# A change to a kernel

A Trainium2 kernel in raw Bass. Each change is traced through the code before it is run; then its result is given, and at the end why.

## The inputs

From the reference program:

~~~python
kernel_name = 'mk_flamingo_gated_d1_seqx_r8_3ce19a'
~~~

The reference program's inputs, by name, type and shape:

~~~text
x: float32 [64, 64, 128]
ctx_1024: float32 [64, 64, 128]
mask_Bx1xS2_if1: int32 [64, 1, 64]
g_xattn: float32 [1]
g_ffn: float32 [1]
L0_xattn_Wq: float32 [128, 128]
L0_xattn_bq: float32 [128]
L0_xattn_Wk: float32 [128, 128]
L0_xattn_bk: float32 [128]
L0_xattn_Wv: float32 [128, 128]
L0_xattn_bv: float32 [128]
L0_xattn_Wo: float32 [128, 128]
L0_xattn_bo: float32 [128]
L0_ffn_W1: float32 [8, 128, 512]
L0_ffn_b1: float32 [8, 512]
L0_ffn_W2: float32 [8, 512, 128]
L0_ffn_b2: float32 [8, 128]
L0_ffn_Wr: float32 [128, 8]
L0_ffn_br: float32 [8]
~~~

## The kernel

This version passes the check below. Parts that the changes do not touch are left out, as marked.

~~~python
import math
from contextlib import ExitStack
import numpy as np
import concourse.bass as bass
from concourse import mybir
F32 = mybir.dt.float32
F16 = mybir.dt.float16
I32 = mybir.dt.int32
ALU = mybir.AluOpType
ACT = mybir.ActivationFunctionType
AX = mybir.AxisListType
P = 128
B, S, D = 64, 64, 128
H, HD = 16, 8
T = B * S // P
NE, FF = 8, 512
FC = FF // P
NS = T + NE - 1
NA = 4
STK = 32
ROW_MAX, ROW_MASK = 24, 25
# ... lines 22 to 27 left out
RING = 4
C_ID, C_SEL, C_COS, C_SIN = 0, 128, 256, 512
C_IOTA, C_REV, C_TILE, C_PART, C_ONE, C_POW, C_EPS, NCF = 768, 896, 904, 936, 937, 953, 954, 955
K_ID, K_TRI, K_ONE, K_EXP, NCH = 0, 128, 256, 384, 384 + NE * P
def constants():
# ... lines 33 to 37 left out
    half = HD // 2
# ... lines 39 to 42 left out
    s = np.stack([-sin, sin], axis=-1).reshape(S, HD)
    f[:, C_COS:C_COS + 2 * D] = np.tile(c, (P // S, 2 * H))
    f[:, C_SIN:C_SIN + 2 * D] = np.tile(s, (P // S, 2 * H))
# ... lines 46 to 49 left out
    f[:, C_ONE:C_ONE + H] = 1
# ... lines 51 to 58 left out
        e[32 + i, i, :] = 1
    return f, h
def wait(eng, sem, n):
# ... lines 62 to 67 stand in the diff
    with stack:
        def sb(name, shape, dt=F32):
            return stack.enter_context(nc.sbuf_tensor(name, shape, dt))
        def sem(name):
            return stack.enter_context(nc.semaphore(name))
        cf = sb("cf", [P, NCF])
        ch = sb("ch", [P, NCH], F16)
        ident = cf[:, C_ID:C_ID + P]
        sel = cf[:, C_SEL:C_SEL + P]
        cos_t = cf[:, C_COS:C_COS + 2 * D]
        sin_t = cf[:, C_SIN:C_SIN + 2 * D]
        iota = cf[:, C_IOTA:C_IOTA + P]
        power = cf[:, C_POW:C_POW + 1]
        eps = cf[:, C_EPS:C_EPS + 1]
        ident_h = ch[:, K_ID:K_ID + P]
        tri_h = ch[:, K_TRI:K_TRI + P]
# ... lines 84 to 92 stand in the diff
        bv_bc = sb("bv_bc", [P, D])
        bo_col = sb("bo_col", [P, 1])
        c_tmp = sb("c_tmp", [P, D])
# ... lines 96 to 102 left out
        mask_f = sb("mask_f", [P, T])
        mask_b = sb("mask_b", [P, T])
        wr_f = sb("wr_f", [P, NE])
        wr_h = sb("wr_h", [P, 2, NE], F16)
        br_bc = sb("br_bc", [P, NE])
        w1_f = sb("w1_f", [P, 2, FF])
        w1_h = sb("w1_h", [P, NE, FF], F16)
        w1_l = sb("w1_l", [P, NE, FF], F16)
        w2_f = sb("w2_f", [P, NE, FC, D])
        b1_f = sb("b1_f", [P, FF])
        b1_h = sb("b1_h", [P, FF], F16)
        b2_f = sb("b2_f", [P, D])
        b2_h = sb("b2_h", [P, D], F16)
# ... lines 116 to 121 left out
        z = sb("z", [P, 2, D])
        zcT = sb("zcT", [P, 2, 2, D])
# ... lines 124 to 141 stand in the diff
        st6b = sb("st6b", [P, 2, 6])
        mvb = sb("mvb", [P, 2, 2])
        rstdb = sb("rstdb", [P, 2, 1])
        z2 = sb("z2", [P, 2, D])
        z2T = sb("z2T", [P, 2, 2, P], F16)
# ... lines 147 to 152 left out
        gate_h = sb("gate_h", [P, 2, T], F16)
# ... lines 154 to 157 left out
        oh = sb("oh", [P, T, NE], F16)
# ... lines 159 to 166 left out
        place = sb("place", [P, T, P], F16)
        pay = sb("pay", [P, T, 4, NS], F16)
        tile_h = sb("tile_h", [P, T], F16)
# ... lines 170 to 177 left out
        got_h = got[:, :, :].bitcast(F16)
        gT = sb("gT", [P, 2, 2, P], F16)
        hT = sb("hT", [P, 2, FC, P])
        fin = sb("fin", [P, RING, D])
        ps = [stack.enter_context(nc.psum_tensor(f"ps{i}", [P, 1024], F32)) for i in range(4)]
        bank = [ps[i // 2][:, 512 * (i % 2):512 * (i % 2) + 512] for i in range(8)]
        def f_ps_T(par):
            return bank[par][:, 0:P].bitcast(F16)
        ps_st = ps[0]
        ps_s = ps[1]
# ... lines 188 to 222 stand in the diff
        (f_idx, f_T, f_Tev, f_h, f_gelu, f_y, f_x2, f_fin, f_zero) = (sem(n) for n in (
            "ffn_index", "ffn_transposed", "ffn_copied", "ffn_hidden", "ffn_gelu", "ffn_y", "ffn_x2", "ffn_final",
            "ffn_zeroed"))
        f_got = [sem(f"ffn_gathered{i}") for i in range(RING)]
        f_st = [sem(f"ffn_scattered{i}") for i in range(RING)]
# ... lines 228 to 236 left out
        def tile_of(a, t):
            return a[:, bass.ds(t, 1), :].rearrange("p o n -> p (o n)")
        LAST_LAG = 7
        PRO = 8
        def pipeline(eng, step):
# ... lines 242 to 248 left out
        def stage(i, it, lag, u):
            looped = not isinstance(it, int)
            t0 = i - lag
            on_ = looped or 0 <= t0 < T
            rnd = u + t0 // RING if looped else t0 // RING
            return on_, it - lag, t0 % RING, t0 % 2, rnd
# ... lines 255 to 272 left out
        def _(sp):
            sp.dma_start(cf[:, :], const_f).then_inc(s_const, 16)
            sp.dma_start(x_all[:, 0:4, :], x_d[:, 0:4, :]).then_inc(s_x0, 16)
            sp.dma_start(ch[:, :], const_h).then_inc(s_const, 16)
            for n, w in enumerate((Wq, Wk, Wv, Wo)):
                sp.dma_start(w_nat[:, n, :], w).then_inc(s_wts, 16)
            sp.dma_start(mask_i[:, :], mask.rearrange("(t b) o s -> t (b o s)", b=2)).then_inc(s_wts, 16)
            sp.dma_start(bias_qk[:, 0:D], vec(bq).partition_broadcast(P)).then_inc(s_wts, 16)
            sp.dma_start(bias_qk[:, D:2 * D], vec(bk).partition_broadcast(P)).then_inc(s_wts, 16)
            sp.dma_start(bv_bc[:, :], vec(bv).partition_broadcast(P)).then_inc(s_wts, 16)
            sp.dma_start(bo_col[:, :], bo.rearrange("(p o) -> p o", o=1)).then_inc(s_wts, 16)
            sp.dma_start(gates[:, 0:1], vec(g_x).partition_broadcast(P)).then_inc(s_wts, 16)
            sp.dma_start(gates[:, 1:2], vec(g_f).partition_broadcast(P)).then_inc(s_wts, 16)
            sp.dma_start(wr_f[:, :], Wr).then_inc(s_wts, 16)
            sp.dma_start(br_bc[:, :], vec(br).partition_broadcast(P)).then_inc(s_wts, 16)
            sp.wait_ge(s_z0, 2)
            for r in (0, 32):
                sp.dma_start(b1_f[r:r + NE, :], b1).then_inc(s_bld, 16)
                sp.dma_start(b2_f[r:r + NE, :], b2).then_inc(s_bld, 16)
            sp.dma_start(x_all[:, 4:T, :], x_d[:, 4:T, :]).then_inc(s_x1, 16)
            def step(i, it, u):
# ... lines 294 to 311 stand in the diff
                    wait(sp, st_done, t - RING + 1)
                    for g in range(4):
                        r = slice(STK * g, STK * g + STK)
                        sp.dma_start(kbd[r, s, g // 2, :, g % 2, :],
                                     kT[r, par, :, :].rearrange("p a (b k) -> p (a b) k", b=2)).then_inc(kbd_ld[s], 16)
# ... lines 317 to 322 stand in the diff
            for s in range(RING):
                sp.wait_ge(row_st[s], 16 * T // RING)
        @block.gpsimd
        def _(pool):
            pool.memset(kbd[:, :, :, :, :, :], 0.0).then_inc(s_init, 1)
            pool.wait_ge(s_const, 32)
            pool.wait_ge(s_wts, 16 * 13)
            pool.tensor_tensor(bias_rot[:, :], bias_qk[:, :], cos_t, ALU.mult).then_inc(rope1, 1)
            pool.tensor_tensor(paired(bias_tmp[:, :]), swapped(bias_qk[:, :]), paired(sin_t), ALU.mult).then_inc(rope2, 1)
            pool.wait_ge(rope1, 1)
# ... lines 333 to 339 stand in the diff
                on_, t, s, par, rnd = stage(i, it, 0, u)
                if on_:
                    pool.wait_ge(bn_a, t + 1)
                    pool.tensor_tensor(rvar[:, par, 0:1], mv[:, par, 1:2], eps, ALU.add).then_inc(rv1, 1)
                    pool.wait_ge(rv1, t + 1)
                    pool.tensor_tensor(rstd[:, par, :], rvar[:, par, 0:1], power, ALU.pow).then_inc(rs1, 1)
                on_, t, s, par, rnd = stage(i, it, 5, u)
                if on_:
# ... lines 348 to 353 stand in the diff
                    wait(pool, hi_done, 2 * t - 2)
                    wait(pool, lo_done, 2 * t - 2)
                    pool.tensor_tensor(rot[:, par, :], qk[:, par, :], cos_t, ALU.mult).then_inc(rope1, 1)
                    pool.tensor_tensor(paired(rot_s[:, par, :]), swapped(qk[:, par, :]), paired(sin_t),
                                       ALU.mult).then_inc(rope2, 1)
                    pool.wait_ge(rope2, t + 2)
                    pool.tensor_tensor(rot[:, par, :], rot[:, par, :], rot_s[:, par, :], ALU.add).then_inc(rope3, 1)
                    pool.wait_ge(rope3, t + 2)
                    pool.tensor_tensor(rot[:, par, :], rot[:, par, :], bias_rot[:, :], ALU.add).then_inc(rope_done, 1)
                on_, t, s, par, rnd = stage(i, it, 5, u)
                if on_:
                    pool.wait_ge(bn2_a, t + 1)
                    pool.tensor_tensor(rvar[:, par, 1:2], mvb[:, par, 1:2], eps, ALU.add).then_inc(rv2, 1)
                    pool.wait_ge(rv2, t + 1)
                    pool.tensor_tensor(rstdb[:, par, :], rvar[:, par, 1:2], power, ALU.pow).then_inc(rs2, 1)
                on_, t, s, par, rnd = stage(i, it, 1, u)
                if on_:
# ... lines 371 to 379 stand in the diff
            for s in range(RING):
                pool.wait_ge(row_st[s], 16 * T // RING)
            def ffn(i, it, u):
                on_, t, s, par, rnd = fstage(i, it, 0, u)
                if on_:
# ... lines 385 to 390 stand in the diff
                        bounds_check=B * S - 1, oob_is_err=False).then_inc(f_got[s], 16)
# ... lines 392 to 397 stand in the diff
                        bounds_check=B * S - 1, oob_is_err=False).then_inc(f_st[s], 16)
            ffn_pipeline(pool, ffn)
            for s in range(RING):
                pool.wait_ge(f_st[s], 16 * len(range(s, NS, RING)))
        @block.scalar
# ... lines 403 to 417 stand in the diff
                if on_:
# ... lines 419 to 428 stand in the diff
                    act.wait_ge(s_w1ld[it % 2], 16 * (it // 2 + 1))
                    act.activation(w1_h[:, it, :], w1_f[:, it % 2, :], ACT.Copy, scale=W1_SCALE).then_inc(s_w1hi, 1)
                on_, t, s, par, rnd = stage(i, it, 1, u)
                if on_:
                    act.wait_ge(proj_done, t + 1)
                    wait(act, rope_done, t - 1)
                    act.activation(qk[:, par, :], ps_proj[:, 0:2 * D], ACT.Copy).then_inc(qk_ev, 1)
# ... lines 436 to 442 stand in the diff
                    wait(act, pv_done, t - RING + 1)
                    v_ps = ps_proj[:, 2 * D:3 * D].rearrange("p (j hh d) -> p j hh d", hh=2, d=HD)
                    for b in range(2):
                        for hh in range(2):
                            act.activation(vx[64 * hh:64 * hh + 64, s, b, :, 16 * hh:16 * hh + HD],
                                           v_ps[64 * b:64 * b + 64, :, hh, :], ACT.Copy).then_inc(v_ev, 1)
                on_, t, s, par, rnd = stage(i, it, 4, u)
                if on_:
                    act.wait_ge(st_done, t + 1)
# ... lines 452 to 457 stand in the diff
                    wait(act, lg_done, t - 1)
                    act.activation(z2T[:, par, :, :].rearrange("p a n -> p (a n)"), ps_z2, ACT.Copy).then_inc(z2T_ev, 1)
# ... lines 460 to 462 left out
            def ffn(i, it, u):
                on_, t, s, par, rnd = fstage(i, it, 2, u)
                if on_:
                    act.wait_ge(f_T, t + 1)
                    wait(act, f_h, t - 1)
                    act.activation(gT[:, par, :, :].rearrange("p a n -> p (a n)"), f_ps_T(par), ACT.Copy).then_inc(f_Tev, 1)
                on_, t, s, par, rnd = fstage(i, it, 3, u)
                if on_:
                    act.wait_ge(f_h, t + 1)
                    wait(act, f_y, t - 1)
                    act.activation(hT[:, par, :, :].rearrange("p c n -> p (c n)"), bank[2 + par], ACT.Gelu,
                                   scale=1.0 / W1_SCALE).then_inc(f_gelu, 1)
            ffn_pipeline(act, ffn)
        @block.tensor
# ... lines 477 to 493 stand in the diff
                    pe.wait_ge(z_rdy, t + 1)
                    pe.wait_ge(ctx_ld[s], rnd * 16 + 16)
                    wait(pe, zcT_ev, t)
                    wait(pe, z2T_ev, t - 5)
                    pe.transpose(ps_zc[:, 0:D], z[:, par, :], ident)
                    pe.transpose(ps_zc[:, D:2 * D], ctx_sb[:, s, :], ident).then_inc(zcT_done, 1)
                on_, t, s, par, rnd = stage(i, it, 4, u)
# ... lines 501 to 518 stand in the diff
                    pe.wait_ge(zcT_ev, t + 1)
                    wait(pe, v_ev, t * 4)
                    wait(pe, lg_ev, t - 6)
                    pe.matmul(ps_proj[:, 0:D], zcT[:, par, 0, :], wT[:, 0, :], start=True, stop=True)
                    pe.matmul(ps_proj[:, D:3 * D], zcT[:, par, 1, :], wT[:, 1:3, :].rearrange("p a n -> p (a n)"),
                              start=True, stop=True).then_inc(proj_done, 1)
                on_, t, s, par, rnd = stage(i, it, 5, u)
                if on_:
# ... lines 527 to 533 stand in the diff
                            c = (j // 4) * P + b * S
                            mm = pe.matmul(ps_o[r:r + 32, c:c + S], vx[:, s, b, j, :], pr[:, par, b, j, :],
                                           start=True, stop=True)
# ... lines 537 to 575 stand in the diff
                    wait(pe, z2T_ev, t)
                    pe.wait_ge(zcT_ev, t + 6 if not isinstance(t, int) else min(t + 6, T))
                    for n in range(2):
                        mm = pe.transpose(ps_z2[:, P * n:P * n + P], row_h[:, s, (2 + n) * D:(3 + n) * D], ident_h)
                    mm.then_inc(z2T_done, 1)
                on_, t, s, par, rnd = stage(i, it, 7, u)
                if on_:
                    pe.wait_ge(z2T_ev, t + 1)
                    pe.wait_ge(s_wrs, 2)
                    wait(pe, v_ev, t * 4 + 28 if not isinstance(t, int) else min(t * 4 + 28, 4 * T))
# ... lines 586 to 592 left out
            pe.matmul(bank[0][:, 0:T * NE], tri_h, ohf, start=True, stop=True)
            pe.matmul(bank[1][:, 0:T * NE], ones_h, ohf, start=True, stop=True).then_inc(r_pe, 1)
            pe.wait_ge(r_pay, 6)
            for t in range(T):
                mm = pe.matmul(bank[2][:, 0:4 * NS], place[:, t, :], pay[:, t, :, :].rearrange("p c n -> p (c n)"),
                               start=(t == 0), stop=(t == T - 1))
            mm.then_inc(r_pe, 1)
# ... lines 600 to 605 left out
            def ffn(i, it, u):
                on_, t, s, par, rnd = fstage(i, it, 2, u)
                if on_:
                    pe.wait_ge(f_got[s], rnd * 16 + 16)
                    wait(pe, f_Tev, t - 1)
                    for n in range(2):
                        mm = pe.transpose(f_ps_T(par)[:, P * n:P * n + P], got_h[:, s, (2 + n) * D:(3 + n) * D], ident_h)
                    mm.then_inc(f_T, 1)
                on_, t, s, par, rnd = fstage(i, it, 3, u)
                if on_:
# ... lines 616 to 618 left out
                    for c in range(FC):
                        o = bank[2 + par][:, P * c:P * c + P]
                        w_h = w1_h[:, bass.ds(e, 1), P * c:P * c + P].rearrange("p o n -> p (o n)")
                        w_l = w1_l[:, bass.ds(e, 1), P * c:P * c + P].rearrange("p o n -> p (o n)")
                        one = exp_h[:, bass.ds(e, 1), :].rearrange("p o n -> p (o n)")
# ... lines 624 to 626 left out
                        mm = pe.matmul(o, w_l, gT[:, par, 0, :], start=False, stop=True)
                    mm.then_inc(f_h, 1)
                on_, t, s, par, rnd = fstage(i, it, 4, u)
                if on_:
# ... lines 631 to 633 left out
                    o = bank[4 + par][:, 0:D]
                    one = exp_h[:, bass.ds(e, 1), :].rearrange("p o n -> p (o n)")
                    pe.matmul(o, one, b2_h[:, :], start=True, stop=False)
                    for c in range(FC):
                        mm = pe.matmul(o, hT[:, par, c, :], w2_f[:, bass.ds(e, 1), c, :].rearrange("p o n -> p (o n)"),
                                       start=False, stop=(c == FC - 1))
                    mm.then_inc(f_y, 1)
            ffn_pipeline(pe, ffn)
        @block.vector
# ... lines 643 to 660 stand in the diff
            dve.tensor_tensor(c_tmp[:, :], w_nat[:, 3, :], bv_bc[:, :], ALU.mult).then_inc(s_prep, 1)
            dve.wait_ge(s_prep, 1)
            dve.tensor_reduce(c_col[:, 0:1], c_tmp[:, :], AX.X, ALU.add).then_inc(s_prep, 1)
            dve.wait_ge(s_prep, 2)
            dve.wait_ge(s_tg, 1)
            dve.tensor_scalar(c_col[:, 1:2], c_col[:, 0:1], bo_col[:, :], tg[:, 0:1], ALU.add, ALU.mult).then_inc(s_prep, 1)
            dve.wait_ge(s_prep, 3)
            dve.tensor_scalar(c_bc[:, :], ones_h, c_col[:, 1:2], None, ALU.mult).then_inc(s_prep, 1)
            dve.tensor_copy(wr_h[:, 0, :], wr_f[:, :]).then_inc(s_wrs, 1)
            dve.wait_ge(s_wrs, 1)
            dve.tensor_tensor(wr_h[:, 1, :], wr_f[:, :], wr_h[:, 0, :], ALU.subtract).then_inc(s_wrs, 1)
            dve.wait_ge(s_bld, 64)
            dve.tensor_scalar(b1_h[:, :], b1_f[:, :], W1_SCALE, None, ALU.mult).then_inc(s_bh, 1)
            dve.tensor_copy(b2_h[:, :], b2_f[:, :]).then_inc(s_bh, 1)
            dve.wait_ge(s_bh, 2)
            lo = slice(32, 32 + NE)
# ... lines 677 to 683 stand in the diff
            def ring_wait(sems, t, u, back, per):
                i_, it_ = t
                looped = not isinstance(it_, int)
                t0 = i_ - back
                if looped or t0 >= 0:
                    n = (u + t0 // RING if looped else t0 // RING) + 1
                    dve.wait_ge(sems[t0 % RING], n * per)
            def step(i, it, u):
                on_, t, s, par, rnd = stage(i, it, 0, u)
                if on_:
                    if isinstance(it, int) and it == 4:
# ... lines 695 to 706 stand in the diff
                    ring_wait(kbd_ld, (i - 2, it), u, 2, 64)
                    dve.tensor_copy(kT[:, par, :, :].rearrange("p a n -> p (a n)"), ps_stk[:, NA * P:2 * NA * P]
                                    ).then_inc(k_ev, 1)
                on_, t, s, par, rnd = stage(i, it, 0, u)
                if on_:
                    dve.wait_ge(rs1, t + 1)
                    wait(dve, zcT_done, t - 1)
                    dve.tensor_scalar(z[:, par, :], tile_of(x_all, t), mv[:, par, 0:1], rstd[:, par, :],
                                      ALU.subtract, ALU.mult).then_inc(z_rdy, 1)
                if isinstance(it, int) and it < NE:
                    dve.wait_ge(s_w1hi, it + 1)
                    dve.scalar_tensor_tensor(out=w1_l[:, it, :], in0=w1_f[:, it % 2, :], scalar=W1_SCALE,
# ... lines 719 to 738 stand in the diff
                    dve.wait_ge(xg_done, t + 1)
                    wait(dve, row_st[s], rnd * 16)
                    wait(dve, z2T_done, t - RING + 1)
                    dve.scalar_tensor_tensor(out=row[:, s, 0:D], in0=ps_op, scalar=tg[:, 0:1], in1=xg[:, par, :],
                                             op0=ALU.mult, op1=ALU.add).then_inc(x2_done, 1)
# ... lines 744 to 776 stand in the diff
                    dve.tensor_tensor(tile_of(logit, t), ps_lg, br_bc[:, :], ALU.add).then_inc(lg_ev, 1)
            pipeline(dve, step)
# ... lines 779 to 783 left out
            def bc(a, n):
                return a.rearrange("p (t o) -> p t o", o=1).broadcast_to([P, T, n])
            def over_t(a, n):
                return a.rearrange("p (o n) -> p o n", o=1).broadcast_to([P, T, n])
# ... lines 788 to 791 left out
            dve.tensor_tensor(ldif[:, :, :], logit[:, :, :], bc(lmax[:, :], NE), ALU.subtract).then_inc(r_dif, 1)
            then(dve.tensor_tensor(eq[:, :, :], logit[:, :, :], bc(lmax[:, :], NE), ALU.is_equal))
            then(dve.tensor_tensor(cand[:, :, :], eq[:, :, :], over_t(cf[:, C_REV:C_REV + NE], NE), ALU.mult))
# ... lines 795 to 836 left out
            for c, v in ((1, tile_h[:, :]), (2, gate_h[:, 0, :]), (3, gate_h[:, 1, :])):
                dve.tensor_tensor(pay[:, :, c, :], pay[:, :, 0, :], bc(v, NS), ALU.mult).then_inc(r_pay, 1)
# ... lines 839 to 841 left out
            then(dve.tensor_tensor(te_c[:, :, :],
                                   cf[0:1, C_IOTA:C_IOTA + NS].rearrange("p (n o) -> p n o", o=1).broadcast_to([1, NS, NE - 1]),
                                   base[0:1, 1, 5:4 + NE].rearrange("p (o n) -> p o n", o=1).broadcast_to([1, NS, NE - 1]),
# ... lines 845 to 848 left out
            got_ps = bank[2][:, 0:4 * NS].rearrange("p (c n) -> p c n", c=4)
            then(dve.tensor_copy(idx[:, 0, :], got_ps[:, 0, :]))
            then(dve.tensor_scalar(idx[:, 1, :], idx[:, 0, :], 0.0, OUT_OF_RANGE, ALU.is_equal, ALU.mult))
            then(dve.scalar_tensor_tensor(out=idx[:, 2, :], in0=got_ps[:, 1, :], scalar=float(P), in1=idx[:, 1, :],
                                          op0=ALU.mult, op1=ALU.add))
# ... lines 854 to 857 left out
            then(dve.tensor_scalar(slot_gate[:, 0, :], slot_gate[:, 1, :], tg[:, 1:2], None, ALU.mult))
            dve.memset(got[:, :, :], 0.0).then_inc(f_zero, 1)
            dve.engine_nop().then_inc(r_tiles, 1)
            def ffn(i, it, u):
                on_, t, s, par, rnd = fstage(i, it, 0, u)
# ... lines 863 to 873 stand in the diff
                if on_:
                    dve.wait_ge(f_y, t + 1)
                    dve.wait_ge(f_x2, t + 1)
                    dve.scalar_tensor_tensor(out=fin[:, s, :], in0=bank[4 + par][:, 0:D],
                                             scalar=slot_gate[:, 0, bass.ds(t, 1)], in1=fin[:, s, :],
                                             op0=ALU.mult, op1=ALU.add).then_inc(f_fin, 1)
# ... lines 880 to 883 left out
def kernel(**inputs):
# ... lines 885 to 893 left out
    rows = nc.dram_tensor("rows", (B * S, ROW), F32, kind="Internal").ap()
# ... lines 895 to 898 left out
~~~

## The check

Each version is built for the chip and then run in the instruction-level simulator with its race detector on. The run must end, and the outputs must be finite and agree with the reference within bounds. A version can fail by a data race, a semaphore race, a deadlock, NaN or inf, wrong values, a read of memory that it has not written, or a refusal by the build. The simulator fills memory that was never written with NaN and refuses most reads of bytes that still belong to an earlier tile.

## Change 1, to the kernel above

~~~diff
--- before.py
+++ after.py
@@ -62,6 +62,8 @@
     if isinstance(n, int) and n <= 0:
         return
     eng.wait_ge(sem, n)
+def alone(eng, passed):
+    eng.sem_inc(passed, 1)
 def build(nc, x, ctx_in, mask, g_x, g_f, Wq, bq, Wk, bk, Wv, bv, Wo, bo, W1, b1, W2, b2, Wr, br,
           const_f, const_h, rows, out):
     stack = ExitStack()
@@ -84,9 +86,7 @@
         ones_h = ch[:, K_ONE:K_ONE + P]
         exp_h = ch[:, K_EXP:].rearrange("p (e n) -> p e n", e=NE)
         w_nat = sb("w_nat", [P, 4, D])
-        wo_pad = sb("wo_pad", [P, H, 16])
-        wT = sb("wT", [P, 3, D])
-        woT = sb("woT", [P, 2, D])
+        wT = sb("wT", [P, 4, D])
         bias_qk = sb("bias_qk", [P, 2 * D])
         bias_rot = sb("bias_rot", [P, 2 * D])
         bias_tmp = sb("bias_tmp", [P, 2 * D])
@@ -124,18 +124,19 @@
         qk = sb("qk", [P, 2, 2 * D])
         rot = sb("rot", [P, 2, 2 * D])
         rot_s = sb("rot_s", [P, 2, 2 * D])
-        stk = sb("stk", [P, 2, 2, H, STK], F16)
+        stq = sb("stq", [P, RING, H, STK], F16)
+        stk = sb("stk", [P, 2, H, STK], F16)
         kT = sb("kT", [P, 2, NA, P], F16)
         qT = sb("qT", [P, RING, NA, P], F16)
+        q2T = sb("q2T", [P, 2, NA, P], F16)
         kbd = sb("kbd", [P, RING, 2, 2 * NA, 2, S], F16)
         vx = sb("vx", [P, RING, 2, 8, 32])
         mx = sb("mx", [P, 2, H])
-        nm = sb("nm", [P, 2, H], F16)
-        nmT = sb("nmT", [H, 2, P], F16)
         pr = sb("pr", [P, 2, 2, 8, S])
         oT = sb("oT", [P, 2, 2, P])
-        rden = sb("rden", [P, 2, 2, P])
-        on = sb("on", [P, 2, 2, P])
+        rden = sb("rden", [P, 2, H])
+        on = sb("on", [P, 2, D])
+        onT = sb("onT", [P, 2, P])
         xg = sb("xg", [P, 2, D])
         row = sb("row", [P, RING, ROW])
         row_h = row[:, :, :].bitcast(F16)
@@ -188,35 +189,36 @@
         ps_zc = bank[4][:, 0:2 * D]
         ps_z2 = bank[4][:, 256:384].bitcast(F16)
         ps_stk = bank[5].bitcast(F16)
-        ps_den = bank[5][:, 0:2 * P]
+        ps_oT = bank[5][:, 0:2 * P]
+        ps_onT = bank[5][:, 256:256 + P]
         ps_proj = bank[6][:, 0:3 * D]
         ps_lg = bank[6][:, 384:384 + NE]
-        ps_mT = bank[7][0:H, 0:64].bitcast(F16)
-        ps_o = bank[7][:, 64:64 + 2 * P]
-        ps_op = bank[7][:, 320:320 + D]
+        ps_q2 = bank[7][:, 0:2 * P].bitcast(F16)
+        ps_o = bank[7][:, 256:256 + 2 * P]
+        ps_op = bank[7][:, 0:D]
         s_const, s_wts, s_x0, s_x1, s_w1hi, s_w1lo, s_w2ld, s_bld = (sem(n) for n in (
             "const_loaded", "weights_loaded", "x_first_loaded", "x_loaded", "w1_hi_made", "w1_lo_made", "w2_loaded",
             "expert_biases_loaded"))
         s_w1ld = [sem(f"w1_loaded{i}") for i in range(2)]
         s_z0, s_wrs, s_bh, s_mb = sem("zeroed"), sem("router_split"), sem("expert_biases_split"), sem("mask_bias_made")
-        s_init, s_wop, s_mn, s_prep, s_setT, s_setE, s_tg = (sem(n) for n in (
-            "buffers_zeroed", "wo_padded", "mask_ready", "setup_steps", "setup_transposed", "setup_copied", "gates_ready"))
+        s_init, s_mn, s_prep, s_setT, s_setE, s_tg = (sem(n) for n in (
+            "buffers_zeroed", "mask_ready", "setup_steps", "setup_transposed", "setup_copied", "gates_ready"))
         ctx_ld = [sem(f"ctx_loaded{i}") for i in range(RING)]
         kbd_ld = [sem(f"kbd_loaded{i}") for i in range(RING)]
-        max_ld = [sem(f"max_loaded{i}") for i in range(RING)]
         row_st = [sem(f"row_stored{i}") for i in range(RING)]
         (bn_s, bn_a, rs1, z_rdy, zcT_done, zcT_ev, proj_done, qk_ev, v_ev, rope1, rope2, rope3, rope_done,
-         hi_done, lo_done, stk_done, k_ev, q_ev, s_done, mx_done, nm_done, mT_done, mT_ev, st_done, p_rdy,
-         pv_done, o_ev, den_done, rden_done, on_done, op_done, xg_done, x2_done, bn2_s, bn2_a, rs2, z2_done,
+         hi_done, lo_done, stk_done, k_ev, q_ev, s_done, mx_done, nm_done, q2_done, q2_ev, st_done, p_rdy,
+         pv_done, o_ev, oT_done, rden_done, on_done, onT_done, onT_ev, op_done, xg_done, x2_done, bn2_s, bn2_a, rs2, z2_done,
          zh_done, zl_done, z2T_done, z2T_ev, lg_done, lg_ev) = (sem(n) for n in (
              "stats", "mean_var", "rstd_made", "z_made", "zc_transposed", "zc_copied", "projected", "qk_copied",
              "v_copied", "rope_cos", "rope_sin", "rope_sum", "rope_made", "hi_made", "lo_made",
              "stacks_transposed", "k_copied", "q_copied", "scores_made", "max_made", "negmax_made",
-             "max_transposed", "max_copied", "scoresT_made", "probs_made", "pv_made", "o_copied",
-             "den_made", "rden_made", "o_normalised", "attn_projected", "xg_made", "x2_made", "stats2",
+             "q2_transposed", "q2_copied", "scoresT_made", "probs_made", "pv_made", "o_copied",
+             "o_transposed", "rden_made", "o_normalised", "on_transposed", "on_copied", "attn_projected", "xg_made", "x2_made", "stats2",
              "mean_var2", "rstd2_made", "z2_made", "z2_hi_made", "z2_lo_made", "z2_transposed", "z2_copied",
              "logits_made", "logits_copied"))
-        rv1, rv2 = sem("var_eps"), sem("var_eps2")
+        sp_passed, pool_passed, dve_passed = sem("sp_passed"), sem("pool_passed"), sem("dve_passed")
+        rv1, rv2, mrow = sem("var_eps"), sem("var_eps2"), sem("max_row_cleared")
         km_done, kb_done, f_io = sem("keys_masked"), sem("mask_rows_made"), sem("ffn_index_out")
         r_dif, r_oh, r_pay = sem("route_differences"), sem("route_onehot"), sem("route_payload")
         r_step, r_exp, r_pe, r_tiles = (sem(n) for n in ("route_step", "route_exp", "route_products", "route_tiles"))
@@ -294,18 +296,13 @@
                 on_, t, s, par, rnd = stage(i, it, 0, u)
                 if on_:
                     wait(sp, zcT_done, t - RING + 1)
+                    alone(sp, sp_passed)
                     sp.dma_start(ctx_sb[:, s, :], ctx_d[bass.ds(t, 1), :, :].rearrange("o p d -> (o p) d")
                                  ).then_inc(ctx_ld[s], 16)
                 if isinstance(it, int) and it < NE:
                     wait(sp, s_w1lo, it - 1)
                     sp.dma_start(w1_f[:, it % 2, :], W1[it]).then_inc(s_w1ld[it % 2], 16)
                     sp.dma_start(w2_f[:, it, :, :], W2[it].rearrange("(c p) d -> p c d", p=P)).then_inc(s_w2ld, 16)
-                on_, t, s, par, rnd = stage(i, it, 4, u)
-                if on_:
-                    sp.wait_ge(mT_ev, t + 1)
-                    for a in range(NA):
-                        sp.dma_start(qT[ROW_MAX:P:STK, s, a, :], nmT[4 * a:4 * a + 4, par, :]
-                                     ).then_inc(max_ld[s], 16)
                 on_, t, s, par, rnd = stage(i, it, 2, u)
                 if on_:
                     sp.wait_ge(k_ev, t + 1)
@@ -317,6 +314,7 @@
                 on_, t, s, par, rnd = stage(i, it, 6, u)
                 if on_:
                     sp.wait_ge(zl_done, t + 1)
+                    alone(sp, sp_passed)
                     sp.dma_start(rows_d[bass.ds(t, 1), :, :].rearrange("o p n -> (o p) n"), row[:, s, :]
                                  ).then_inc(row_st[s], 16)
             pipeline(sp, step)
@@ -333,7 +331,7 @@
             pool.wait_ge(rope2, 1)
             pool.tensor_tensor(bias_rot[:, :], bias_rot[:, :], bias_tmp[:, :], ALU.add).then_inc(rope3, 1)
             pool.wait_ge(rope3, 1)
-            pool.wait_ge(s_setE, 7)
+            pool.wait_ge(s_setE, 6)
             pool.wait_ge(s_x0, 16)
             pool.wait_ge(s_x1, 16)
             def step(i, it, u):
@@ -348,6 +346,10 @@
                     wait(pool, x2_done, t - 1)
                     pool.tensor_tensor(xg[:, par, :], tile_of(x_all, t), attn_c[:, :], ALU.add).then_inc(xg_done, 1)
                 on_, t, s, par, rnd = stage(i, it, 1, u)
+                if on_:
+                    wait(pool, q2_done, t - RING + 1)
+                    alone(pool, pool_passed)
+                    pool.memset(stq[:, s, :, ROW_MAX:ROW_MAX + 1], 0.0).then_inc(mrow, 1)
                 if on_:
                     pool.wait_ge(qk_ev, t + 1)
                     pool.wait_ge(rope1, t + 1)
@@ -371,9 +373,9 @@
                     pool.wait_ge(hi_done, 2 * t + 2)
                     q_f = rot[:, par, 0:D].rearrange("p (h d) -> p h d", d=HD)
                     k_f = rot[:, par, D:2 * D].rearrange("p (h d) -> p h d", d=HD)
-                    pool.tensor_tensor(stk[:, par, 0, :, 16:24], q_f, stk[:, par, 0, :, 0:8], ALU.subtract
+                    pool.tensor_tensor(stq[:, s, :, 16:24], q_f, stq[:, s, :, 0:8], ALU.subtract
                                        ).then_inc(lo_done, 1)
-                    pool.tensor_tensor(stk[:, par, 1, :, 8:16], k_f, stk[:, par, 1, :, 0:8], ALU.subtract
+                    pool.tensor_tensor(stk[:, par, :, 8:16], k_f, stk[:, par, :, 0:8], ALU.subtract
                                        ).then_inc(lo_done, 1)
             pipeline(pool, step)
             pool.wait_ge(f_zero, 1)
@@ -385,6 +387,7 @@
                     pool.wait_ge(f_idx, t + 1)
                     wait(pool, f_x2, t - RING + 1)
                     wait(pool, f_T, t - RING + 1)
+                    alone(pool, pool_passed)
                     pool.indirect_dma_start(
                         out=got[:, s, :], out_offset=None, in_=rows,
                         in_offset=bass.IndirectOffsetOnAxis(ap=idx_s[:, s:s + 1], axis=0),
@@ -392,6 +395,7 @@
                 on_, t, s, par, rnd = fstage(i, it, 4, u)
                 if on_:
                     pool.wait_ge(f_fin, t + 1)
+                    alone(pool, pool_passed)
                     pool.indirect_dma_start(
                         out=out_d, out_offset=bass.IndirectOffsetOnAxis(ap=idx_o[:, s:s + 1], axis=0),
                         in_=fin[:, s, :], in_offset=None,
@@ -403,15 +407,12 @@
         def _(act):
             act.wait_ge(s_wts, 16 * 13)
             act.activation(tg[:, :], gates[:, :], ACT.Tanh).then_inc(s_tg, 1)
-            for n in range(3):
+            for n in range(4):
                 act.wait_ge(s_setT, n + 1)
                 act.activation(wT[:, n, :], bank[n][:, 0:D], ACT.Copy).then_inc(s_setE, 1)
-            for n in range(2):
-                act.wait_ge(s_setT, n + 4)
-                act.activation(woT[:, n, :], bank[3 + n][:, 0:D], ACT.Copy).then_inc(s_setE, 1)
+            act.wait_ge(s_setT, 5)
+            act.activation(mask_f[:, :], bank[5][:, 0:T], ACT.Copy).then_inc(s_setE, 1)
             act.wait_ge(s_setT, 6)
-            act.activation(mask_f[:, :], bank[5][:, 0:T], ACT.Copy).then_inc(s_setE, 1)
-            act.wait_ge(s_setT, 7)
             act.activation(attn_c[:, :], bank[6][:, 0:D], ACT.Copy).then_inc(s_setE, 1)
             def step(i, it, u):
                 on_, t, s, par, rnd = stage(i, it, 1, u)
@@ -419,10 +420,15 @@
                     act.wait_ge(zcT_done, t + 1)
                     wait(act, proj_done, t - 1)
                     act.activation(zcT[:, par, :, :].rearrange("p a n -> p (a n)"), ps_zc, ACT.Copy).then_inc(zcT_ev, 1)
+                on_, t, s, par, rnd = stage(i, it, 4, u)
+                if on_:
+                    act.wait_ge(q2_done, t + 1)
+                    wait(act, st_done, t - 1)
+                    act.activation(q2T[:, par, :, :].rearrange("p a n -> p (a n)"), ps_q2, ACT.Copy).then_inc(q2_ev, 1)
                 on_, t, s, par, rnd = stage(i, it, 2, u)
                 if on_:
                     act.wait_ge(k_ev, t + 1)
-                    wait(act, st_done, t - RING + 1)
+                    wait(act, s_done, t - RING + 1)
                     act.activation(qT[:, s, :, :].rearrange("p a n -> p (a n)"), ps_stk[:, 0:NA * P], ACT.Copy
                                    ).then_inc(q_ev, 1)
                 if isinstance(it, int) and it < NE:
@@ -436,7 +442,7 @@
                 on_, t, s, par, rnd = stage(i, it, 5, u)
                 if on_:
                     act.wait_ge(pv_done, t + 1)
-                    wait(act, on_done, t - 1)
+                    wait(act, oT_done, t - 1)
                     act.activation(oT[:, par, :, :].rearrange("p a n -> p (a n)"), ps_o, ACT.Copy).then_inc(o_ev, 1)
                 on_, t, s, par, rnd = stage(i, it, 1, u)
                 if on_:
@@ -452,6 +458,11 @@
                     wait(act, pv_done, t - 1)
                     act.activation(pr[:, par, :, :, :].rearrange("p b j q -> p (b j q)"), ps_st[:, :], ACT.Exp,
                                    scale=SCALE).then_inc(p_rdy, 1)
+                on_, t, s, par, rnd = stage(i, it, 5, u)
+                if on_:
+                    act.wait_ge(onT_done, t + 1)
+                    wait(act, op_done, t - 1)
+                    act.activation(onT[:, par, :], ps_onT, ACT.Copy).then_inc(onT_ev, 1)
                 on_, t, s, par, rnd = stage(i, it, 6, u)
                 if on_:
                     act.wait_ge(z2T_done, t + 1)
@@ -477,17 +488,13 @@
         def _(pe):
             pe.wait_ge(s_const, 32)
             pe.wait_ge(s_wts, 16 * 13)
-            for n in range(3):
+            for n in range(4):
                 pe.transpose(bank[n][:, 0:D], w_nat[:, n, :], ident).then_inc(s_setT, 1)
-            pe.wait_ge(s_wop, 2)
-            for n in range(2):
-                pe.transpose(bank[3 + n][:, 0:D], wo_pad[:, 8 * n:8 * n + 8, :].rearrange("p h c -> p (h c)"), ident
-                             ).then_inc(s_setT, 1)
             pe.wait_ge(s_mn, 2)
             pe.transpose(bank[5][:, 0:T], mask_n[:, :], cf[0:T, C_ID:C_ID + T]).then_inc(s_setT, 1)
             pe.wait_ge(s_prep, 4)
             pe.matmul(bank[6][:, 0:D], c_bc[:, :], ident, start=True, stop=True).then_inc(s_setT, 1)
-            pe.wait_ge(s_setE, 7)
+            pe.wait_ge(s_setE, 6)
             def step(i, it, u):
                 on_, t, s, par, rnd = stage(i, it, 1, u)
                 if on_:
@@ -501,18 +508,23 @@
                 if on_:
                     pe.wait_ge(nm_done, t + 1)
                     wait(pe, x2_done, t - 1)
-                    pe.transpose(ps_mT, nm[:, par, :], ident_h).then_inc(mT_done, 1)
+                    for a in range(NA):
+                        mm = pe.transpose(ps_q2[:, P * a:P * a + P],
+                                          stq[:, s, 4 * a:4 * a + 4, :].rearrange("p h r -> p (h r)"), ident_h)
+                    mm.then_inc(q2_done, 1)
                 on_, t, s, par, rnd = stage(i, it, 2, u)
                 if on_:
                     pe.wait_ge(lo_done, 2 * t + 2)
                     pe.wait_ge(hi_done, 2 * t + 2)
-                    wait(pe, rden_done, t - 3)
+                    wait(pe, onT_ev, t - 3)
+                    pe.wait_ge(mrow, t + 1)
                     wait(pe, q_ev, t)
                     for w in range(2):
                         for a in range(NA):
                             c = (w * NA + a) * P
+                            src = stk[:, par, :, :] if w else stq[:, s, :, :]
                             mm = pe.transpose(ps_stk[:, c:c + P],
-                                              stk[:, par, w, 4 * a:4 * a + 4, :].rearrange("p h r -> p (h r)"), ident_h)
+                                              src[:, 4 * a:4 * a + 4, :].rearrange("p h r -> p (h r)"), ident_h)
                     mm.then_inc(stk_done, 1)
                 on_, t, s, par, rnd = stage(i, it, 1, u)
                 if on_:
@@ -527,7 +539,7 @@
                     pe.wait_ge(p_rdy, t + 1)
                     pe.wait_ge(v_ev, t * 4 + 4)
                     wait(pe, x2_done, t)
-                    wait(pe, mT_ev, t + 2 if not isinstance(t, int) else min(t + 2, T))
+                    wait(pe, q2_ev, t + 2 if not isinstance(t, int) else min(t + 2, T))
                     for b in range(2):
                         for j in range(8):
                             r = 32 * (j % 4)
@@ -537,39 +549,50 @@
                     mm.then_inc(pv_done, 1)
                 on_, t, s, par, rnd = stage(i, it, 4, u)
                 if on_:
-                    pe.wait_ge(max_ld[s], rnd * 64 + 64)
+                    pe.wait_ge(q2_ev, t + 1)
                     wait(pe, p_rdy, t)
                     for b in range(2):
                         for j in range(8):
                             mm = pe.matmul(ps_st[:, 512 * b + S * j:512 * b + S * j + S],
                                            kbd[:, s, j % 2, 2 * (j // 2) + b, :, :].rearrange("p h k -> p (h k)"),
-                                           qT[:, s, j // 2, S * b:S * b + S], start=True, stop=True)
+                                           q2T[:, par, j // 2, S * b:S * b + S], start=True, stop=True)
                     mm.then_inc(st_done, 1)
                 on_, t, s, par, rnd = stage(i, it, 5, u)
                 if on_:
                     pe.wait_ge(o_ev, t + 1)
-                    wait(pe, rden_done, t)
+                    wait(pe, onT_ev, t)
                     wait(pe, q_ev, t + 4 if not isinstance(t, int) else min(t + 4, T))
                     for n in range(2):
-                        mm = pe.matmul(ps_den[:, P * n:P * n + P], sel, oT[:, par, n, :], start=True, stop=True)
-                    mm.then_inc(den_done, 1)
-                on_, t, s, par, rnd = stage(i, it, 3, u)
-                if on_:
-                    pe.wait_ge(kbd_ld[s], rnd * 64 + 64)
-                    pe.wait_ge(q_ev, t + 1)
-                    wait(pe, mx_done, t)
-                    for j in range(8):
+                        mm = pe.transpose(ps_oT[:, P * n:P * n + P], oT[:, par, n, :], ident)
+                    mm.then_inc(oT_done, 1)
+                def scores(t, s, par, rnd, half):
+                    if half == 0:
+                        pe.wait_ge(kbd_ld[s], rnd * 64 + 64)
+                        pe.wait_ge(q_ev, t + 1)
+                        wait(pe, mx_done, t)
+                    for j in range(4 * half, 4 * half + 4):
                         for b in range(2):
                             mm = pe.matmul(ps_s[S * b:S * b + S, P * j:P * j + P], qT[:, s, j // 2, S * b:S * b + S],
-                                           kbd[:, s, j % 2, 2 * (j // 2) + b, :, :].rearrange("p h k -> p (h k)"), start=True, stop=True)
-                    mm.then_inc(s_done, 1)
+                                           kbd[:, s, j % 2, 2 * (j // 2) + b, :, :].rearrange("p h k -> p (h k)"),
+                                           start=True, stop=True)
+                    if half == 1:
+                        mm.then_inc(s_done, 1)
+                on_, t, s, par, rnd = stage(i, it, 3, u)
+                if on_:
+                    scores(t, s, par, rnd, 0)
                 on_, t, s, par, rnd = stage(i, it, 5, u)
                 if on_:
                     pe.wait_ge(on_done, t + 1)
+                    pe.transpose(ps_onT, on[:, par, :], ident).then_inc(onT_done, 1)
+                on_, t, s, par, rnd = stage(i, it, 3, u)
+                if on_:
+                    scores(t, s, par, rnd, 1)
+                on_, t, s, par, rnd = stage(i, it, 5, u)
+                if on_:
+                    pe.wait_ge(onT_ev, t + 1)
+                    pe.wait_ge(q2_ev, t + 2 if not isinstance(t, int) else min(t + 2, T))
                     pe.wait_ge(o_ev, t + 1)
-                    for n in range(2):
-                        mm = pe.matmul(ps_op, on[:, par, n, :], woT[:, n, :], start=(n == 0), stop=(n == 1))
-                    mm.then_inc(op_done, 1)
+                    pe.matmul(ps_op, onT[:, par, :], wT[:, 3, :], start=True, stop=True).then_inc(op_done, 1)
                 on_, t, s, par, rnd = stage(i, it, 6, u)
                 if on_:
                     pe.wait_ge(zl_done, t + 1)
@@ -643,18 +666,16 @@
         def _(dve):
             dve.memset(b1_f[:, :], 0.0).then_inc(s_z0, 1)
             dve.memset(b2_f[:, :], 0.0).then_inc(s_z0, 1)
-            dve.memset(stk[:, :, :, :, :], 0.0).then_inc(s_z0, 1)
+            dve.memset(stk[:, :, :, :], 0.0).then_inc(s_z0, 1)
+            dve.memset(stq[:, :, :, :], 0.0).then_inc(s_z0, 1)
             dve.memset(vx[:, :, :, :, :], 0.0).then_inc(s_z0, 1)
-            dve.memset(wo_pad[:, :, :], 0.0).then_inc(s_wop, 1)
-            dve.wait_ge(s_z0, 4)
-            dve.memset(stk[:, :, 0, :, ROW_MASK:ROW_MASK + 1], 1.0).then_inc(s_z0, 1)
-            dve.memset(stk[:, :, 1, :, ROW_MAX:ROW_MAX + 1], 1.0).then_inc(s_z0, 1)
+            dve.wait_ge(s_z0, 5)
+            dve.memset(stq[:, :, :, ROW_MASK:ROW_MASK + 1], 1.0).then_inc(s_z0, 1)
+            dve.memset(stk[:, :, :, ROW_MAX:ROW_MAX + 1], 1.0).then_inc(s_z0, 1)
             for hh in range(2):
                 dve.memset(vx[64 * hh:64 * hh + 64, :, :, :, 16 * hh + HD:16 * hh + HD + 1], 1.0).then_inc(s_z0, 1)
             dve.wait_ge(s_wts, 16 * 13)
             dve.wait_ge(s_const, 32)
-            dve.wait_ge(s_wop, 1)
-            dve.tensor_copy(wo_pad[:, :, 0:HD], w_nat[:, 3, :].rearrange("p (h d) -> p h d", d=HD)).then_inc(s_wop, 1)
             dve.tensor_copy(mask_n[:, :], mask_i[:, :]).then_inc(s_mn, 1)
             dve.wait_ge(s_mn, 1)
             dve.tensor_scalar(mask_n[:, :], mask_n[:, :], 0.0, None, ALU.not_equal).then_inc(s_mn, 1)
@@ -677,7 +698,7 @@
             dve.scalar_tensor_tensor(out=b1_h[lo, :], in0=b1_f[lo, :], scalar=W1_SCALE, in1=b1_h[lo, :],
                                      op0=ALU.mult, op1=ALU.subtract).then_inc(s_bh, 1)
             dve.tensor_tensor(b2_h[lo, :], b2_f[lo, :], b2_h[lo, :], ALU.subtract).then_inc(s_bh, 1)
-            dve.wait_ge(s_setE, 6)
+            dve.wait_ge(s_setE, 5)
             dve.tensor_scalar(mask_b[:, :], mask_f[:, :], 1.0, -MASKED, ALU.subtract, ALU.mult).then_inc(s_mb, 1)
             dve.wait_ge(s_mb, 1)
             dve.wait_ge(s_x0, 16)
@@ -695,12 +716,19 @@
                         dve.wait_ge(s_x1, 16)
                     dve.bn_stats(st6[:, par, :], tile_of(x_all, t)).then_inc(bn_s, 1)
                     dve.wait_ge(bn_s, t + 1)
+                    alone(dve, dve_passed)
                     dve.bn_aggr(mv[:, par, :], st6[:, par, :]).then_inc(bn_a, 1)
-                on_, t, s, par, rnd = stage(i, it, 4, u)
-                if on_:
-                    dve.wait_ge(mT_done, t + 1)
-                    ring_wait(max_ld, (i - 4, it), u, 2, 64)
-                    dve.tensor_copy(nmT[:, par, :], ps_mT).then_inc(mT_ev, 1)
+                on_, t, s, par, rnd = stage(i, it, 6, u)
+                if on_:
+                    dve.wait_ge(rs2, t + 1)
+                    wait(dve, zl_done, t - 1)
+                    dve.tensor_scalar(z2[:, par, :], row[:, s, 0:D], mvb[:, par, 0:1], rstdb[:, par, :],
+                                      ALU.subtract, ALU.mult).then_inc(z2_done, 1)
+                    dve.wait_ge(z2_done, t + 1)
+                    dve.tensor_copy(row_h[:, s, 2 * D:3 * D], z2[:, par, :]).then_inc(zh_done, 1)
+                    dve.wait_ge(zh_done, t + 1)
+                    dve.tensor_tensor(row_h[:, s, 3 * D:4 * D], z2[:, par, :], row_h[:, s, 2 * D:3 * D], ALU.subtract
+                                      ).then_inc(zl_done, 1)
                 on_, t, s, par, rnd = stage(i, it, 2, u)
                 if on_:
                     dve.wait_ge(stk_done, t + 1)
@@ -719,20 +747,39 @@
                                              in1=w1_h[:, it, :], op0=ALU.mult, op1=ALU.subtract).then_inc(s_w1lo, 1)
                 on_, t, s, par, rnd = stage(i, it, 5, u)
                 if on_:
-                    dve.wait_ge(den_done, t + 1)
+                    dve.wait_ge(oT_done, t + 1)
                     wait(dve, on_done, t - 1)
-                    dve.reciprocal(rden[:, par, :, :].rearrange("p a n -> p (a n)"), ps_den).then_inc(rden_done, 1)
+                    o_ps = ps_oT.rearrange("p (h c) -> p h c", c=16)
+                    dve.reciprocal(rden[:, par, :], o_ps[:, :, HD]).then_inc(rden_done, 1)
                     dve.wait_ge(rden_done, t + 1)
-                    wait(dve, op_done, t - 1)
-                    dve.tensor_tensor(on[:, par, :, :], oT[:, par, :, :], rden[:, par, :, :], ALU.mult).then_inc(on_done, 1)
+                    wait(dve, onT_done, t - 1)
+                    dve.tensor_tensor(on[:, par, :].rearrange("p (h d) -> p h d", d=HD), o_ps[:, :, 0:HD],
+                                      rden[:, par, :].rearrange("p (h o) -> p h o", o=1).broadcast_to([P, H, HD]),
+                                      ALU.mult).then_inc(on_done, 1)
+                on_, t, s, par, rnd = stage(i, it, 1, u)
+                if on_:
+                    dve.wait_ge(rope_done, t + 1)
+                    wait(dve, stk_done, t - 1)
+                    wait(dve, q2_done, t - RING + 1)
+                    q_f = rot[:, par, 0:D].rearrange("p (h o d) -> p h o d", d=HD, o=1)
+                    k_f = rot[:, par, D:2 * D]
+                    dve.tensor_scalar(k_f, k_f, mask_f[:, bass.ds(t, 1)], None, ALU.mult).then_inc(km_done, 1)
+                    dve.tensor_copy(stq[:, s, :, 0:16].rearrange("p h (c d) -> p h c d", c=2),
+                                    q_f.broadcast_to([P, H, 2, HD])).then_inc(hi_done, 1)
+                    dve.tensor_scalar(stk[:, par, :, ROW_MASK], cf[:, C_ONE:C_ONE + H], mask_b[:, bass.ds(t, 1)],
+                                      None, ALU.mult).then_inc(kb_done, 1)
+                    dve.wait_ge(km_done, t + 1)
+                    k_hi = stk[:, par, :, 0:32].rearrange("p h (c d) -> p h c d", c=2)[:, :, :, 0:HD]
+                    dve.tensor_copy(k_hi, k_f.rearrange("p (h o d) -> p h o d", d=HD, o=1).broadcast_to([P, H, 2, HD])
+                                    ).then_inc(hi_done, 1)
                 on_, t, s, par, rnd = stage(i, it, 3, u)
                 if on_:
                     dve.wait_ge(s_done, t + 1)
                     dve.tensor_reduce(mx[:, par, :], ps_s[:, :].rearrange("p (h k) -> p h k", k=S), AX.X, ALU.max
                                       ).then_inc(mx_done, 1)
                     dve.wait_ge(mx_done, t + 1)
-                    wait(dve, mT_done, t - 1)
-                    dve.tensor_scalar(nm[:, par, :], mx[:, par, :], -1.0, None, ALU.mult).then_inc(nm_done, 1)
+                    dve.wait_ge(stk_done, t + 1)
+                    dve.tensor_scalar(stq[:, s, :, ROW_MAX], mx[:, par, :], -1.0, None, ALU.mult).then_inc(nm_done, 1)
                 on_, t, s, par, rnd = stage(i, it, 5, u)
                 if on_:
                     dve.wait_ge(op_done, t + 1)
@@ -744,33 +791,8 @@
                     dve.wait_ge(x2_done, t + 1)
                     dve.bn_stats(st6b[:, par, :], row[:, s, 0:D]).then_inc(bn2_s, 1)
                     dve.wait_ge(bn2_s, t + 1)
+                    alone(dve, dve_passed)
                     dve.bn_aggr(mvb[:, par, :], st6b[:, par, :]).then_inc(bn2_a, 1)
-                on_, t, s, par, rnd = stage(i, it, 1, u)
-                if on_:
-                    dve.wait_ge(rope_done, t + 1)
-                    wait(dve, stk_done, t - 1)
-                    q_f = rot[:, par, 0:D].rearrange("p (h o d) -> p h o d", d=HD, o=1)
-                    k_f = rot[:, par, D:2 * D]
-                    dve.tensor_scalar(k_f, k_f, mask_f[:, bass.ds(t, 1)], None, ALU.mult).then_inc(km_done, 1)
-                    dve.tensor_copy(stk[:, par, 0, :, 0:16].rearrange("p h (c d) -> p h c d", c=2),
-                                    q_f.broadcast_to([P, H, 2, HD])).then_inc(hi_done, 1)
-                    dve.tensor_scalar(stk[:, par, 1, :, ROW_MASK], cf[:, C_ONE:C_ONE + H], mask_b[:, bass.ds(t, 1)],
-                                      None, ALU.mult).then_inc(kb_done, 1)
-                    dve.wait_ge(km_done, t + 1)
-                    k_hi = stk[:, par, 1, :, 0:32].rearrange("p h (c d) -> p h c d", c=2)[:, :, :, 0:HD]
-                    dve.tensor_copy(k_hi, k_f.rearrange("p (h o d) -> p h o d", d=HD, o=1).broadcast_to([P, H, 2, HD])
-                                    ).then_inc(hi_done, 1)
-                on_, t, s, par, rnd = stage(i, it, 5, u)
-                if on_:
-                    dve.wait_ge(rs2, t + 1)
-                    wait(dve, zl_done, t - 1)
-                    dve.tensor_scalar(z2[:, par, :], row[:, s, 0:D], mvb[:, par, 0:1], rstdb[:, par, :],
-                                      ALU.subtract, ALU.mult).then_inc(z2_done, 1)
-                    dve.wait_ge(z2_done, t + 1)
-                    dve.tensor_copy(row_h[:, s, 2 * D:3 * D], z2[:, par, :]).then_inc(zh_done, 1)
-                    dve.wait_ge(zh_done, t + 1)
-                    dve.tensor_tensor(row_h[:, s, 3 * D:4 * D], z2[:, par, :], row_h[:, s, 2 * D:3 * D], ALU.subtract
-                                      ).then_inc(zl_done, 1)
                 on_, t, s, par, rnd = stage(i, it, 7, u)
                 if on_:
                     dve.wait_ge(lg_done, t + 1)
@@ -863,11 +885,13 @@
                 if on_:
                     if s != s or not isinstance(it, int) or it >= RING:
                         dve.wait_ge(f_got[s], rnd * 16)
+                    alone(dve, dve_passed)
                     dve.tensor_copy(idx_s[:, s:s + 1], idx[:, 3, bass.ds(t, 1)]).then_inc(f_idx, 1)
                 on_, t, s, par, rnd = fstage(i, it, 2, u)
                 if on_:
                     dve.wait_ge(f_got[s], rnd * 16 + 16)
                     wait(dve, f_st[s], rnd * 16)
+                    alone(dve, dve_passed)
                     dve.tensor_copy(idx_o[:, s:s + 1], idx[:, 3, bass.ds(t, 1)]).then_inc(f_io, 1)
                     dve.tensor_copy(fin[:, s, :], got[:, s, 0:D]).then_inc(f_x2, 1)
                 on_, t, s, par, rnd = fstage(i, it, 4, u)
~~~

### Trace

1. The hunks in order:
- `alone` is new: `sem_inc` on `sp_passed`, `pool_passed` or `dve_passed`.
- `wo_pad` and `woT` go; `wT` has 4 planes.
- `stk` splits into `stq` (ring of 4) and `stk` (2). `q2T` and `onT` are new, `nm` and `nmT` go, and `rden` and `on` change shape.
- Bank 5 holds `ps_stk`, `ps_oT`, `ps_onT`. Bank 7 holds `ps_q2`/`ps_op` at fp32 columns 0:256 and `ps_o` at 256:512.
- Semaphores: `max_ld`, `mT_*`, `den_done`, `s_wop` out; `q2_*`, `oT_done`, `onT_*`, `mrow` in.
- SP: the max DMAs go.
- Pool: `s_setE` 6, a memset of column ROW_MAX, lo writes to `stq`/`stk`.
- ACT: four weight copies, a q2T copy, an onT copy, changed waits.
- PE: setup, q2 transposes, `ps_oT` transposes, scores in two halves, onT transpose, one projection matmul.
- DVE: memsets, z2 moved to stage 6 at the front, the stage-1 block moved before the max, new normalisation.

2. Setup counts. PE increments `s_setT` at four weights (4), mask (5), `attn_c` (6). ACT waits n+1, then 5, then 6, and raises `s_setE` to 4, 5, 6. DVE needs `mask_f` and waits 5; Pool and PE wait 6. DVE memsets b1, b2, stk, stq, vx give `s_z0` 5, met by `dve.wait_ge(s_z0, 5)`; SP's wait for 2 still means b1 and b2. These counts agree.

3. Space. Per partition: stacks +2048, q2T +2048, wo_pad/woT/wT −1536, nm/nmT −576, rden −1920, on −1024, onT +1024. The net is +64 bytes.

4. Is `alone` harmful? Nothing waits on the three semaphores, so no wait can be met wrongly. The preceding wait still holds the in-order sequencer before the DMA or `bn_aggr` behind it. No value depends on it.

5. Bank 7 in iteration i. PE writes q2 of tile i-4 after `wait(pe, x2_done, t - 1)`, that is i-5, so DVE has read `ps_op` of tile i-6. ACT's read of `ps_o` of i-6 was awaited before that tile's projection (`o_ev, t + 1`). PV of i-5 waits `q2_ev` t+2 = i-3, so ACT has read `ps_q2` of i-4. The projection of i-5 waits `o_ev` and `q2_ev`. ACT and DVE never read the bank together: `ps_o` of i-5 exists only after `x2_done` i-5. The next q2 waits for `x2_done` of i-5. PSUM must be guarded by bank and quadrant, as the Trainium skill's PSUM page says; each hand-over here is whole-bank.

6. Bank 5. Stacks of tile i-2 wait `onT_ev` t-3 = i-5 (tile i-6 copied out, which follows `on_done`) and `q_ev` t (tile i-3, which ACT reads only after `k_ev`). oT of i-5 waits `q_ev` t+4 = i-1, so tile i-2's K and Q have left. onT waits `on_done` t+1, so both DVE reads of `ps_oT` are over. At i=5, t=0, `q_ev` 4 means tiles 0 to 3, all available by iteration 5. At t=31 the clamp gives 32. No overlap remains in this bank.

7. `stq` slots. Tile 4 reuses slot 0: Pool's memset and DVE's hi copy both wait `q2_done` 1, the last read of tile 0. Pool lo follows `hi_done` 2t+2. PE's first transposes wait `mrow` t+1, hi and lo. DVE's negative max then waits `dve.wait_ge(stk_done, t + 1)`, so it follows both the memset and the read of zeros. The q2 transposes wait `nm_done`. Could Pool's column 24 write hit DVE's columns 0:16? The bytes are 48:50 against 0:32 per head; disjoint.

8. Other buffers:
- `qT` is read only by scores now; ACT waits `s_done` t-3.
- `q2T` with two planes waits `st_done` t-1.
- `oT` waits `oT_done` t-1.
- `rden` waits `on_done` t-1; `on` waits `onT_done` t-1; `onT` waits `op_done` t-1.
- `kbd` reuse still waits `st_done` t-3. The st matmuls' own `kbd` data was awaited in the scores of the iteration before.
Each of these counts names tile t-2 for a pair or t-4 for a ring.

9. Values. PV leaves head 8n + p//16, component p%16 at partition p, plane n. Transposed, column is 16h + c. `vx` carries 1.0 at 16*hh+HD, so `o_ps[:, :, HD]` is the denominator, and columns 0:8 are the numerators. `on` is token by 8h+d; its transpose against `wT[:, 3, :]` (Wo transposed) gives on·Woᵀ, the same form as the Q projection. Q carries hi, hi, lo and K carries hi, lo, hi; row 24 is q's max against K's ones, row 25 is ones against the mask bias. The first scores see 0 in row 24, the second −max in fp16, rounded as before.

10. Operand rules. The `on` product has one PSUM input (`o_ps`) and one SBUF input, which is allowed. `ps_q2` is 512 fp16 over 256 fp32 columns, unit step, even runs, so transposed fp16 pairs land in place. All matmuls in banks 5 and 7 are non-accumulating, so cleared written-bits cost nothing. Pool touches only SBUF.

11. Does the new DVE order deadlock? z2 of tile i-6 at the front waits `rs2` i-5, which Pool makes in iteration i-1 from `bn2_a` of iteration i-1. K copy waits PE's stack of i-2, whose `lo_done` and `mrow` come from iteration i-1. on of i-5 waits oT, which needs ACT's `o_ev` and `q_ev`; ACT needs `k_ev`, already issued by DVE. ACT then reaches v, exp (PE st precedes oT), and onT, which PE issues after scores half 0 (`kbd_ld` of i-3 was issued in i-1, `mx_done` of i-4 also). Pool's rope needs `qk_ev` only, and its later `bn2_a` wait needs DVE's hi copy, max and x2, none of which waits for Pool's lo of the same iteration. There is no cycle.

12. z2 moved by one iteration: are `mvb`, `rstdb` and `row` still intact? Tile t's z2 runs in iteration t+6; tile t+2's `bn2` runs in t+7. `row` slot reuse happens at t+9 after `row_st` and `z2T_done`. SP and PE both wait `zl_done` in stage 6. Later z2T of i-6 still waits `zcT_ev` i.

13. Left-out lines could name a removed tensor or another `s_z0` count; that cannot be settled from the printed lines.

14. Weighing. No printed access lacks an order, and no count is off. The riskiest new access is the negative max written into `stq` column 24, which shares bytes with Pool's memset and PE's first read; `dve.wait_ge(stk_done, t + 1)` together with `pe.wait_ge(mrow, t + 1)` closes it. Next is bank 7's sharing, closed by the `q2_ev` and `x2_done` waits. The forecast is that this version passes.

Verdict before the run: it passes the check (chance of passing: 86 in 100).

### Result

The version passed the check.

## Why change 1 passed

A near version failed with a semaphore race:

~~~text
SemaphoreRace: SP (I-75) waits for semaphore $100 const_loaded >= 16, which can be met by SP (I-52) (incremented it to 16) and also by SP (I-54) (incremented it to 32): on hardware the wait may pass after either.
~~~

From that version to this one (the hunks that bear on the fault; 7 others are left out):

~~~diff
--- before.py
+++ after.py
@@ -63,6 +63,6 @@
         return
     eng.wait_ge(sem, n)
-def alone(eng, sem, n):
-    eng.wait_ge(sem, n)
+def alone(eng, passed):
+    eng.sem_inc(passed, 1)
 def build(nc, x, ctx_in, mask, g_x, g_f, Wq, bq, Wk, bk, Wv, bv, Wo, bo, W1, b1, W2, b2, Wr, br,
           const_f, const_h, rows, out):
@@ -218,4 +218,5 @@
              "mean_var2", "rstd2_made", "z2_made", "z2_hi_made", "z2_lo_made", "z2_transposed", "z2_copied",
              "logits_made", "logits_copied"))
+        sp_passed, pool_passed, dve_passed = sem("sp_passed"), sem("pool_passed"), sem("dve_passed")
         rv1, rv2, mrow = sem("var_eps"), sem("var_eps2"), sem("max_row_cleared")
         km_done, kb_done, f_io = sem("keys_masked"), sem("mask_rows_made"), sem("ffn_index_out")
@@ -296,5 +297,5 @@
                 if on_:
                     wait(sp, zcT_done, t - RING + 1)
-                    alone(sp, s_const, 16)
+                    alone(sp, sp_passed)
                     sp.dma_start(ctx_sb[:, s, :], ctx_d[bass.ds(t, 1), :, :].rearrange("o p d -> (o p) d")
                                  ).then_inc(ctx_ld[s], 16)
@@ -314,5 +315,5 @@
                 if on_:
                     sp.wait_ge(zl_done, t + 1)
-                    alone(sp, s_const, 16)
+                    alone(sp, sp_passed)
                     sp.dma_start(rows_d[bass.ds(t, 1), :, :].rearrange("o p n -> (o p) n"), row[:, s, :]
                                  ).then_inc(row_st[s], 16)
~~~

The place where it could most easily break is the marker put before SP's DMAs. `alone` now runs `eng.sem_inc(passed, 1)` on `sp_passed`, and no printed line waits on that semaphore, so no wait can be met by the wrong increment.

In the near version `alone(sp, s_const, 16)` was a wait. SP raises `s_const` by 16 for `cf` and by 16 again for `ch`, with nothing on SP ordering the two completions. The message names a wait for 16 that the increment to 16 and the increment to 32 can both meet. I-52 and I-54 are likely those two loads, and I-75 likely the first such wait. The rule is the message's. The Trainium skill's DMA page agrees: two DMAs in flight on one semaphore can fill a partial count. The near version's markers on the vector and Pool engines are not among the printed hunks, and the message does not name them.

In the printed lines the wait for 16 guarded no data: neither the context load nor the row store reads `cf` or `ch`. Harm on a chip is therefore unlikely, though not run.

The real hand-overs of the reworked attention hold by other lines: `dve.wait_ge(stk_done, t + 1)` and `pe.wait_ge(mrow, t + 1)` for column 24 of `stq`, and the `q2_ev`, `x2_done`, `onT_ev` and `q_ev` waits for banks 7 and 5.

The trace in hindsight. The forecast was right. Step 4 decided the marker; steps 5 to 8 closed the shared banks and slots, and their counts and the 64-byte sum recompute.

Step 10 is false in "All matmuls in banks 5 and 7 are non-accumulating": the FFN group in `bank[4 + par]` uses bank 5 at par 1 and accumulates, opened by `start=True`.

Step 11 is false in "Pool's rope needs `qk_ev` only": it also has `wait(pool, hi_done, 2 * t - 2)` and the `lo_done` one, and the memset ahead of it has `wait(pool, q2_done, t - RING + 1)`. These name work of earlier iterations, so no cycle follows.

Step 13 left unseen names and an `s_z0` count open; the pass settles them for the build and simulator. Step 4's "Nothing waits" rested on printed lines.

To carry over. When a marker is placed before a DMA, check whether it waits or only increments: a wait for 16 on a semaphore that two unordered DMAs, both possibly still in flight, each raise by 16 is a race, while a marker's `sem_inc` that nothing waits on is not.
